# Loop order and waits of the adjacency gather on the tensor engine in a pipelined four-layer graph-network kernel

A Trainium2 kernel in raw Bass, reviewed for correctness before it was run.

## The reference

~~~python
import numpy as np
import jax
import jax.numpy as jnp
def _softmax(x, axis=-1):
    return jax.nn.softmax(x, axis=axis)
def _gelu(x):
    return jax.nn.gelu(x, approximate=True)
def _silu(x):
    return jax.nn.silu(x)
def _sigmoid(x):
    return jax.nn.sigmoid(x)
def _layernorm(x, axis=-1, eps=1e-05):
    m = jnp.mean(x, axis=axis, keepdims=True)
    v = jnp.var(x, axis=axis, keepdims=True)
    return (x - m) / jnp.sqrt(v + eps)
def _scatter_add(tgt, idx, src, axis=0):
    return tgt.at[idx].add(src)
def _segment_sum(src, seg, n):
    return jax.ops.segment_sum(src, seg, n)
kernel_name = 'mk_adj_resnorm_d4_adj_r2_f75899'
def setup_inputs(seed: int=0):
    np.random.seed(seed)
    _w = jnp.asarray
    def _rec_inputs():
        import jax
        import jax.numpy as jnp
        _gk = jax.random.key(seed)
        x = 7.22e-05 + 1 * jax.random.normal(jax.random.fold_in(_gk, 1), (16, 512, 256), jnp.float32)
        _a = jax.random.bernoulli(jax.random.fold_in(_gk, 2), 0.03125, (512, 512))
        _af = _a.astype(jnp.float32)
        adj = _af
        return (x, adj)
    x, adj = _rec_inputs()
    def _L0_gnn_setup():
        import jax, jax.numpy as jnp
        import numpy as np
        B, N, D = (8, 1024, 256)
        key = jax.random.key(seed)
        k1, k2, k3, k4, k5 = jax.random.split(key, 5)
        neuron_states = jax.random.normal(k1, (B, N, D), dtype=jnp.float32)
        adjacency = jax.random.randint(k2, (N, N), 0, 2).astype(jnp.float32)
        scale = 1.0 / np.sqrt(D)
        Wq = jax.random.normal(k3, (D, D), dtype=jnp.float32) * scale
        Wk = jax.random.normal(k4, (D, D), dtype=jnp.float32) * scale
        Wv = jax.random.normal(k5, (D, D), dtype=jnp.float32) * scale
        return {'neuron_states': neuron_states, 'adjacency': adjacency, 'Wq': Wq, 'Wk': Wk, 'Wv': Wv}
    _L0_gnn_all = _L0_gnn_setup()
    _L0_gnn_in = {k: v for k, v in _L0_gnn_all.items() if k in ('Wq', 'Wk', 'Wv')}
    del _L0_gnn_all
    def _L1_gnn_setup():
        import jax, jax.numpy as jnp
        import numpy as np
        B, N, F_IN, F_OUT = (16, 1024, 256, 256)
        key = jax.random.key(seed)
        k1, k2, k3 = jax.random.split(key, 3)
        x = jax.random.normal(k1, (B, N, F_IN), dtype=jnp.float32)
        adj = jax.random.uniform(k2, (N, N), dtype=jnp.float32)
        bound = np.sqrt(6.0 / F_OUT)
        weight = jax.random.uniform(k3, (F_IN, F_OUT), dtype=jnp.float32, minval=-bound, maxval=bound)
        bias = jnp.zeros((F_OUT,), dtype=jnp.float32)
        return {'x': x, 'adj': adj, 'weight': weight, 'bias': bias}
    _L1_gnn_all = _L1_gnn_setup()
    _L1_gnn_in = {k: v for k, v in _L1_gnn_all.items() if k in ('weight', 'bias')}
    del _L1_gnn_all
    def _L2_gnn_setup():
        import jax, jax.numpy as jnp
        import numpy as np
        B, N, D, T = (64, 128, 256, 3)
        def _lin(v, W, b):
            return jnp.einsum('...i,oi->...o', v, W) + b
        key = jax.random.key(seed)
        ks = jax.random.split(key, 12)
        s2 = 1.0 / np.sqrt(2 * D)
        s1 = 1.0 / np.sqrt(D)
        return {'x': jax.random.normal(ks[0], (B, N, D), jnp.float32), 'in_mat': jax.random.uniform(ks[1], (N, N), jnp.float32) / N, 'out_mat': jax.random.uniform(ks[2], (N, N), jnp.float32) / N, 'w3_w': jax.random.normal(ks[3], (D, 2 * D), jnp.float32) * s2, 'w3_b': jnp.zeros((D,), jnp.float32), 'u3_w': jax.random.normal(ks[4], (D, D), jnp.float32) * s1, 'u3_b': jnp.zeros((D,), jnp.float32), 'w4_w': jax.random.normal(ks[5], (D, 2 * D), jnp.float32) * s2, 'w4_b': jnp.zeros((D,), jnp.float32), 'w5_w': jax.random.normal(ks[6], (D, 2 * D), jnp.float32) * s2, 'w5_b': jnp.zeros((D,), jnp.float32), 'u5_w': jax.random.normal(ks[7], (D, D), jnp.float32) * s1, 'u5_b': jnp.zeros((D,), jnp.float32)}
    _L2_gnn_all = _L2_gnn_setup()
    _L2_gnn_in = {k: v for k, v in _L2_gnn_all.items() if k in ('w3_w', 'w3_b', 'u3_w', 'u3_b', 'w4_w', 'w4_b', 'w5_w', 'w5_b', 'u5_w', 'u5_b')}
    del _L2_gnn_all
    def _L3_gnn_setup():
        import jax, jax.numpy as jnp
        import numpy as np
        B, N, D, H = (4, 1024, 256, 8)
        HD = D // H
        key = jax.random.key(seed)
        ks = jax.random.split(key, 10)
        x = jax.random.normal(ks[0], (B, N, D), dtype=jnp.float32)
        adj = (jax.random.uniform(ks[1], (N, N)) < 0.1).astype(jnp.float32)
        s = 1.0 / np.sqrt(D)
        Wq = jax.random.normal(ks[2], (D, D), dtype=jnp.float32) * s
        Wk = jax.random.normal(ks[3], (D, D), dtype=jnp.float32) * s
        Wv = jax.random.normal(ks[4], (D, D), dtype=jnp.float32) * s
        Wo = jax.random.normal(ks[5], (D, D), dtype=jnp.float32) * s
        bq = jnp.zeros((D,), jnp.float32)
        bk = jnp.zeros((D,), jnp.float32)
        bv = jnp.zeros((D,), jnp.float32)
        bo = jnp.zeros((D,), jnp.float32)
        return {'x': x, 'adj': adj, 'Wq': Wq, 'bq': bq, 'Wk': Wk, 'bk': bk, 'Wv': Wv, 'bv': bv, 'Wo': Wo, 'bo': bo}
    _L3_gnn_all = _L3_gnn_setup()
    _L3_gnn_in = {k: v for k, v in _L3_gnn_all.items() if k in ('Wq', 'bq', 'Wk', 'bk', 'Wv', 'bv', 'Wo', 'bo')}
    del _L3_gnn_all
    return {'x': x, 'adj': adj, 'L0_gnn_Wq': _L0_gnn_in['Wq'], 'L0_gnn_Wk': _L0_gnn_in['Wk'], 'L0_gnn_Wv': _L0_gnn_in['Wv'], 'L1_gnn_weight': _L1_gnn_in['weight'], 'L1_gnn_bias': _L1_gnn_in['bias'], 'L2_gnn_w3_w': _L2_gnn_in['w3_w'], 'L2_gnn_w3_b': _L2_gnn_in['w3_b'], 'L2_gnn_u3_w': _L2_gnn_in['u3_w'], 'L2_gnn_u3_b': _L2_gnn_in['u3_b'], 'L2_gnn_w4_w': _L2_gnn_in['w4_w'], 'L2_gnn_w4_b': _L2_gnn_in['w4_b'], 'L2_gnn_w5_w': _L2_gnn_in['w5_w'], 'L2_gnn_w5_b': _L2_gnn_in['w5_b'], 'L2_gnn_u5_w': _L2_gnn_in['u5_w'], 'L2_gnn_u5_b': _L2_gnn_in['u5_b'], 'L3_gnn_Wq': _L3_gnn_in['Wq'], 'L3_gnn_bq': _L3_gnn_in['bq'], 'L3_gnn_Wk': _L3_gnn_in['Wk'], 'L3_gnn_bk': _L3_gnn_in['bk'], 'L3_gnn_Wv': _L3_gnn_in['Wv'], 'L3_gnn_bv': _L3_gnn_in['bv'], 'L3_gnn_Wo': _L3_gnn_in['Wo'], 'L3_gnn_bo': _L3_gnn_in['bo']}
def reference(x, adj, L0_gnn_Wq, L0_gnn_Wk, L0_gnn_Wv, L1_gnn_weight, L1_gnn_bias, L2_gnn_w3_w, L2_gnn_w3_b, L2_gnn_u3_w, L2_gnn_u3_b, L2_gnn_w4_w, L2_gnn_w4_b, L2_gnn_w5_w, L2_gnn_w5_b, L2_gnn_u5_w, L2_gnn_u5_b, L3_gnn_Wq, L3_gnn_bq, L3_gnn_Wk, L3_gnn_bk, L3_gnn_Wv, L3_gnn_bv, L3_gnn_Wo, L3_gnn_bo):
    import jax
    import jax.numpy as jnp
    def _L0_gnn_ref(neuron_states, adjacency, Wq, Wk, Wv):
        import jax, jax.numpy as jnp
        import numpy as np
        B, N, D = (8, 1024, 256)
        q = jnp.einsum('bnd,ed->bne', neuron_states, Wq)
        k = jnp.einsum('bnd,ed->bne', neuron_states, Wk)
        v = jnp.einsum('bnd,ed->bne', neuron_states, Wv)
        rel = jnp.einsum('bnd,bmd->bnm', q, k)
        rel = adjacency.T[None, :, :] * rel
        rel = rel / jnp.linalg.norm(rel, axis=2, keepdims=True)
        return jnp.einsum('bnm,bmd->bnd', rel, v)
    def _L1_gnn_ref(x, adj, weight, bias):
        import jax, jax.numpy as jnp
        import numpy as np
        B, N, F_IN, F_OUT = (16, 1024, 256, 256)
        deg = adj.sum(axis=1)
        deg_inv_sqrt = jnp.where(deg > 0, jax.lax.rsqrt(deg), 0.0)
        norm_adj = adj * deg_inv_sqrt[:, None] * deg_inv_sqrt[None, :]
        support = jnp.einsum('bni,io->bno', x, weight)
        output = jnp.einsum('nm,bmo->bno', norm_adj, support)
        return output + bias
    def _L2_gnn_ref(x, in_mat, out_mat, w3_w, w3_b, u3_w, u3_b, w4_w, w4_b, w5_w, w5_b, u5_w, u5_b):
        import jax, jax.numpy as jnp
        import numpy as np
        B, N, D, T = (64, 128, 256, 3)
        def _lin(v, W, b):
            return jnp.einsum('...i,oi->...o', v, W) + b
        h = x
        for _ in range(T):
            a_in = jnp.einsum('nm,bmd->bnd', in_mat, h)
            a_out = jnp.einsum('nm,bmd->bnd', out_mat, h)
            av = jnp.concatenate([a_in, a_out], axis=-1)
            z = jax.nn.sigmoid(_lin(av, w3_w, w3_b) + _lin(h, u3_w, u3_b))
            r = jax.nn.sigmoid(_lin(av, w4_w, w4_b) + _lin(h, u3_w, u3_b))
            hv = jnp.tanh(_lin(av, w5_w, w5_b) + _lin(r * h, u5_w, u5_b))
            h = (1.0 - z) * h + z * hv
        return h
    def _L3_gnn_ref(x, adj, Wq, bq, Wk, bk, Wv, bv, Wo, bo):
        import jax, jax.numpy as jnp
        import numpy as np
        B, N, D, H = (4, 1024, 256, 8)
        HD = D // H
        b, n, d = x.shape
        q = (x @ Wq + bq).reshape(b, n, H, HD)
        k = (x @ Wk + bk).reshape(b, n, H, HD)
        v = (x @ Wv + bv).reshape(b, n, H, HD)
        scores = jnp.einsum('bqhd,bkhd->bhqk', q, k) / jnp.sqrt(jnp.float32(HD))
        scores = scores + (1.0 - adj)[None, None, :, :] * -1000000000.0
        attn = jax.nn.softmax(scores, axis=-1)
        out = jnp.einsum('bhqk,bkhd->bqhd', attn, v).reshape(b, n, d)
        return out @ Wo + bo
    x = _layernorm(x + _L0_gnn_ref(x, adj, L0_gnn_Wq, L0_gnn_Wk, L0_gnn_Wv), axis=-1)
    x = _layernorm(x + _L1_gnn_ref(x, adj, L1_gnn_weight, L1_gnn_bias), axis=-1)
    x = _layernorm(x + _L2_gnn_ref(x, adj, adj, L2_gnn_w3_w, L2_gnn_w3_b, L2_gnn_u3_w, L2_gnn_u3_b, L2_gnn_w4_w, L2_gnn_w4_b, L2_gnn_w5_w, L2_gnn_w5_b, L2_gnn_u5_w, L2_gnn_u5_b), axis=-1)
    x = _layernorm(x + _L3_gnn_ref(x, adj, L3_gnn_Wq, L3_gnn_bq, L3_gnn_Wk, L3_gnn_bk, L3_gnn_Wv, L3_gnn_bv, L3_gnn_Wo, L3_gnn_bo), axis=-1)
    return x
_drawn_inputs = setup_inputs
def setup_inputs(seed=0):
    import zlib
    import numpy as np
    out = dict(_drawn_inputs(seed))
    spreads = {'L1_gnn_bias': (0.0, 0.1),
     'L2_gnn_w3_b': (0.0, 0.1),
     'L2_gnn_u3_b': (0.0, 0.267),
     'L2_gnn_w4_b': (0.0, 2.0),
     'L2_gnn_w5_b': (0.0, 0.1),
     'L2_gnn_u5_b': (0.0, 0.1),
     'L3_gnn_bq': (0.0, 0.279),
     'L3_gnn_bk': (0.0, 2.0),
     'L3_gnn_bv': (0.0, 0.1),
     'L3_gnn_bo': (0.0, 0.1)}
    factors = {}
    for name, (base, spread) in spreads.items():
        noise = np.random.default_rng([zlib.crc32(name.encode()), seed]).standard_normal(out[name].shape)
        drawn = base * np.exp(spread * noise) if base else spread * noise
        out[name] = jnp.asarray(drawn.astype(out[name].dtype))
    for name, factor in factors.items():
        out[name] = (out[name] * factor).astype(out[name].dtype)
    return out
~~~

## The kernel before

This version failed with a data race:

~~~text
PsumBankConflict: PSUM bank conflict (core 0): PE WRITE(ps) and the earlier Activation READ(ps) both use PSUM bank 1, partitions 0-31, and nothing orders them: the earlier instruction is Activation instruction #47 and engine PE is only synchronized with Activation instructions through #46. Two engines may not access one 2048-byte PSUM bank within the same 32-partition quadrant at the same time, reads included and whether or not their bytes overlap (here partitions 0-127 on Activation and 0-127 on PE): the bank is one single-ported RAM per partition and the hardware does not arbitrate. On trn2 the NEFF runs to completion and NRT reports TRAINIUM_NC_ERROR_TYPE_PSUM_COLLISION (NRT_EXEC_COMPLETED_WITH_ERR, code 1004), a colliding read can return corrupted data and a colliding Activation or DVE write is mostly dropped; measured for every pairing of a PE write, an Activation read or write and a DVE read or write in one block, clean across quadrants and across banks. Order the two with a semaphore wait, or put them on different banks. (neuron-cc's scheduler fences such pairs, in a pass concourse does not run; Tile serializes the accesses to each PSUM bank.)
Prior Instruction I-944 : ACT TensorCopy wait:S[hn_ps]>=2 out=[dt.float32r@ra_set+512:[[16384, 128], [1, 512]]] in=[dt.float32@ps_set+512:[[4096, 128], [1, 512]]]  update:S[hn_h]++1
[cut]
~~~

Parts that the change does not touch are left out, as marked.

~~~python
import numpy as np
from contextlib import ExitStack
import concourse.bass as bass
from concourse import mybir
F32 = mybir.dt.float32
F32R = mybir.dt.float32r
ALU = mybir.AluOpType
ACT = mybir.ActivationFunctionType
AX = mybir.AxisListType
P = 128
STEPS = 3
HEADS = 8
EPS = 1e-5
NEG = 1.0e9
def gnn_stack(nc, x, x_t, adj, wq0, wk0, wv0, w1, b1, w3, bw3, u3, bu3, w4, bw4, w5, bw5, u5, bu5,
              wq, bq, wk, bk, wv, bv, wo, bo, out):
    B, N, D = x.shape
    NT = N // P
    DT = D // P
    HD = D // HEADS
    UNIT = 2 * DT * N
    CHUNKS = 16
    TILES = 2 * CHUNKS
    RING = 10
    SLOTS = 6
    assert NT * D == DT * N and HD == 32 and N == 512 and D == 256
    xv = x.rearrange("b (t p) d -> b p t d", p=P)
    xtv = x_t.rearrange("b (t p) n -> b p t n", p=P)
    ov = out.rearrange("b (t p) d -> b p t d", p=P)
    with ExitStack() as ctx:
        def sb(name, shape, dt=F32):
            return ctx.enter_context(nc.sbuf_tensor(name, shape, dt))
        def sem(name):
            return ctx.enter_context(nc.semaphore(name))
        adj_n = sb("adj_n", [P, NT, N])
        mask = sb("mask", [P, NT, N])
        adjT = sb("adjT", [P, 2, NT, N], F32R)
        wnames = ["g0", "wv0", "w1", "w4", "wd", "w5", "u3", "u5", "wq", "wk", "wv", "wo"]
        W = {n: sb(f"W_{n}", [P, 2, DT, D], F32R) for n in wnames}
# ... lines 40 to 73 left out
        H, L = 0, 1
        XNS = rview(0, NT, D)
        HTS = rview(1, DT, N)
        AB0 = rview(2, DT, N)
        AB1 = rview(3, DT, N)
        UB, RELH, RELL = HTS, whole(3), whole(2)
        SRC = rview(4, 4, N, units=2)
        OT = rview(4, DT, N)
        STK = rview(6, 2, N, units=2)
        X3T = rview(7, DT, N)
        SC = fview(0, RING, N)
        X4 = fview(0, NT, D)
        LATER = RING * N
        REL = fview(LATER, NT, N)
        hT = fview(LATER, DT, N)
        tr = thv = fview(LATER + DT * N, DT, N)
        XS = fview(LATER + DT * N, NT, D)
        tz = fview(LATER + 2 * DT * N, DT, N)
        XIN = fview(LATER + 2 * DT * N, NT, D)
        XT = fview(LATER + 3 * DT * N, DT, N)
        xg, x3 = xn[:, 0], xn[:, 1]
        ps = ctx.enter_context(nc.psum_tensor("ps", [P, 8, N], F32))
        PT_BANK, O_BANK = 6, 7
        QK_BANK = (6, 7, 4, 5)
        CHAIN_G, CHAIN_T, CHAIN_O = 2 * 6 + 2 + 8 * STEPS, 4, 4
# ... lines 99 to 102 left out
        def half(c):
            return slice(2 * c, 2 * c + 2)
        adj_in = sem("adj_loaded"); w0_in = sem("layer_0_weights_loaded"); w2_in = sem("layer_2_weights_loaded")
        w3_in = sem("other_weights_loaded"); c_set = sem("setup_dve_chain")
        VIA_PSUM = ["g0", "wv0", "w4", "wd", "w5", "u3", "u5"]
        WT_BANK = [4, 5, 6, 7, 0, 1, 2]
        DIRECT = ["w1", "wk", "wv", "wo", "wq"]
        s_act = sem("setup_act"); s_dve = sem("setup_dve"); s_pe = sem("setup_pe"); s_pool = sem("setup_pool")
        NW, ND = len(VIA_PSUM), len(DIRECT)
# ... lines 112 to 167 left out
        def _(sp):
# ... lines 169 to 185 left out
            def body(i, t, o):
# ... lines 187 to 194 left out
                if t is not None:
                    for n in range(HEADS):
# ... lines 197 to 204 left out
                        r = slot * HD
                        for c, parts in enumerate((slice(0, 3, 2), slice(1, 4, 2), slice(0, 4, 3), slice(1, 3, 1))):
                            sp.dma_start(f32(STK[c * HD:(c + 1) * HD, slot, :, :]),
                                         f32(SRC[r:r + HD, gr, parts, :])).then_inc(stk[slot], 16)
# ... lines 209 to 217 left out
        def _(gp):
# ... lines 219 to 240 left out
            def split_x(i):
                gp.wait_ge(x_in, 16 * i + 16)
                if not (isinstance(i, int) and i == 0):
                    gp.wait_ge(a_ps, i * 6)
                settle(gp, "pool")
# ... lines 246 to 273 left out
            def body(i, t, o):
# ... lines 275 to 294 left out
                if t is not None:
                    for k in range(1, 5):
                        probabilities(t, k)
                    gp.wait_ge(x3_ps, t * 2 + 2)
                    if isinstance(t, int) and t == 0:
                        gp.wait_ge(s_dve, biases + 1)
                    add_row(x3, crow, xc_r)
# ... lines 302 to 307 left out
        def _(act):
# ... lines 309 to 312 left out
            for s in range(NT):
                act.wait_ge(s_pe, adjT_ps + s + 1)
                copy(adjT[:, H, s], ps[:, s, :]).then_inc(s_act, 1)
            for k, name in enumerate(VIA_PSUM):
                if k == 2:
# ... lines 318 to 320 left out
            act.wait_ge(s_dve, adjT_l + NT)
            nc.scalar.activation(REL, f32(adjT[:, L]), ACT.Abs, accum_out=inexact[:, 0:1]).then_inc(s_act, 1)
            act.wait_ge(w3_in, 16 * W3_LOADS)
            for name in DIRECT:
# ... lines 325 to 327 left out
            def body(i, t, o):
                first = isinstance(i, int) and i == 0
                def prob_copy(b, k, c):
                    if k >= SLOTS:
                        act.wait_ge(pv, b * 4 + ((k - SLOTS) // 4 + 1))
                    elif o is not None and k < 4:
                        act.wait_ge(pv, o * 4 + 4)
                    act.wait_ge(pt_ps, b * TILES + (2 * k + c + 1))
# ... lines 336 to 341 left out
                def out_hi(b, gr):
                    act.wait_ge(pv, b * 4 + (2 * gr + 2))
                    copy(OT[:, H, gr], ps[:, O_BANK, :]).then_inc(ot_h, 1)
                def tiles_hi(dst, b, ready, signal):
                    for d in range(DT):
                        act.wait_ge(ready, i * 2 + (d + 1))
                        copy(dst[:, H, d], ps[:, b + d]).then_inc(signal, 1)
                def y_hi(d):
# ... lines 350 to 371 left out
                if t is not None:
# ... lines 373 to 375 left out
                    for k in range(4):
                        act.wait_ge(qk_ps, t * 4 + (k + 1))
                        if isinstance(t, int) and t == 0:
                            act.wait_ge(s_dve, biases + 1)
                        nc.scalar.activation(SRC[:, k // 2, 2 * (k % 2)], ps[:, QK_BANK[k]], ACT.Identity,
# ... lines 381 to 411 left out
                for j in range(STEPS):
                    A, B_, C, E = [4 * (j + 1) + k for k in range(4)]
# ... lines 414 to 466 left out
        def _(dve):
            TT, STT, TS = nc.vector.tensor_tensor, nc.vector.scalar_tensor_tensor, nc.vector.tensor_scalar
# ... lines 469 to 478 left out
            for s in range(NT):
                dve.wait_ge(s_act, adjT_h + s + 1)
                TT(adjT[:, L, s], ps[:, s, :], f32(adjT[:, H, s]), ALU.subtract).then_inc(s_dve, 1)
            dve.wait_ge(w2_in, 16 * 5)
            prep(TT(st4[:, :, 0:D], st4[:, :, 0:D], st4[:, :, D:2 * D], ALU.add))
# ... lines 484 to 516 left out
            def body(i, t, o):
                first = isinstance(i, int) and i == 0
                count = {"g": 0, "t": 0, "o": 0}
                chains = {"g": (c_g, i, CHAIN_G), "t": (c_t, t, CHAIN_T), "o": (c_o, o, CHAIN_O)}
# ... lines 521 to 546 left out
                def statistics(which, x, k, sums):
# ... lines 548 to 552 left out
                    for c in range(2):
                        variance(which, k, c, marks[c])
                def tile_lo(dst, b, d, ready, value, signal):
                    dve.wait_ge(ready, value)
                    TT(dst[:, L, d], ps[:, b + d], f32(dst[:, H, d]), ALU.subtract).then_inc(signal, 1)
                def out_lo(b, gr):
                    dve.wait_ge(ot_h, b * 2 + (gr + 1))
                    TT(OT[:, L, gr], ps[:, O_BANK, :], f32(OT[:, H, gr]), ALU.subtract).then_inc(ot_l, 1)
                def masked(k):
                    if k == 0 and o is not None:
                        dve.wait_ge(out_done, 16 * o + 16)
                    if k == 0 and isinstance(t, int) and t == 0:
                        dve.wait_ge(s_pool, mask_r + 1)
                    for u in range(2):
                        s = 2 * k + u
                        dve.wait_ge(sc_ps, t * TILES + (s + 1))
                        settle(dve, "dve")
                        nc.vector.tensor_tensor_reduce(
                            out=SC[:, s % RING], in0=ps[:, 4 + u], in1=mask[:, 2 * (k % 8 // 4) + u], scale=-1.0,
                            scalar=3.0e38, op0=ALU.add, op1=ALU.min, accum_out=nmax[:, s:s + 1]).then_inc(ttr, 1)
                def rel_of(c):
                    dve.wait_ge(s_ps, i * 2 + (c + 1))
                    TT(REL[:, half(c)], pair(2 * c), adj_n[:, half(c)], ALU.mult).then_inc(rel_f, 1)
                def rel_lo(c):
                    dve.wait_ge(s_ps, i * 2 + 2)
                    dve.wait_ge(rel_h, i * 2 + (c + 1))
                    TT(RELL[:, half(c)], REL[:, half(c)], f32(RELH[:, half(c)]), ALU.subtract).then_inc(rel_l, 1)
                if t is not None:
                    sums = []
                    for c in range(2):
                        dve.wait_ge(tp_ps, t * 6 + (4 + c + 1))
                        TT(xg[:, half(c)], natural(0)[:, half(c)], xg[:, half(c)], ALU.add).then_inc(x3a, 1)
                if i is not None:
                    tile_lo(AB0, 2, 0, y_h, i * 2 + 1, y_l)
                if t is not None:
                    dve.wait_ge(x3a, t * 2 + 2)
                    n0, n1 = stats_of("t", xg, 2, 0), stats_of("t", xg, 2, 1)
                if i is not None:
                    tile_lo(AB0, 2, 1, y_h, i * 2 + 2, y_l)
                if t is not None:
                    n0, n1 = aggregate("t", 2, 0, n0), aggregate("t", 2, 1, n1)
                    variance("t", 2, 0, n0)
                    variance("t", 2, 1, n1)
                if i is not None:
                    rel_of(0)
                if o is not None:
                    out_lo(o, 1)
                if i is not None:
                    rel_of(1)
                    rel_lo(0)
                    rel_lo(1)
                if o is not None:
                    dve.wait_ge(yo_ps, o * 2 + 2)
                    dve.wait_ge(xc_r, o + 1)
                    TT(X4, natural(4), x3, ALU.add).then_inc(x4a, 1)
                if t is not None:
                    normalize(x3, xg, 2, 0, t)
                    normalize(x3, xg, 2, 1, t, x3_r)
                if i is not None:
                    tile_lo(UB, 0, 0, u_h, i * 2 + 1, u_l)
                    tile_lo(UB, 0, 1, u_h, i * 2 + 2, u_l)
                if t is not None:
                    for d in range(DT):
                        tile_lo(X3T, 4, d, x3_h, t * 2 + (d + 1), x3_l)
                if o is not None:
                    dve.wait_ge(x4a, o + 1)
                    n0, n1 = stats_of("o", X4, 3, 0), stats_of("o", X4, 3, 1)
                    n0, n1 = aggregate("o", 3, 0, n0), aggregate("o", 3, 1, n1)
                    variance("o", 3, 0, n0)
                    variance("o", 3, 1, n1)
                if i is not None:
                    dve.wait_ge(ssq_ps, i + 1)
                    nc.vector.tensor_copy(ssq[:, :], ps[:, 0, 0:NT]).then_inc(ssq_c, 1)
                if o is not None:
                    normalize(X4, X4, 3, 0, o)
                    normalize(X4, X4, 3, 1, o, x4_r)
                if i is not None:
                    dve.wait_ge(rn_r, i + 1)
                    if first:
                        dve.wait_ge(s_pool, wd_l + ND)
                    sums = []
                    for c in range(2):
                        dve.wait_ge(o_ps, i * 2 + (c + 1))
                        for s in (2 * c, 2 * c + 1):
                            ins = STT(xg[:, s], natural(2)[:, s], rnorm[:, s:s + 1], XIN[:, s], ALU.mult, ALU.add)
                        sums.append(mark("g", ins))
                    statistics("g", xg, 0, sums)
                def qk_lo(k):
                    dve.wait_ge(qk_h, t * 4 + (k + 1))
                    STT(SRC[:, k // 2, 2 * (k % 2) + L], ps[:, QK_BANK[k]], cols[:, (BQ, BK)[k % 2], k // 2:k // 2 + 1],
                        f32(SRC[:, k // 2, 2 * (k % 2)]), ALU.add, ALU.subtract).then_inc(qk_l, 1)
                if t is not None:
                    qk_lo(0)
                    qk_lo(1)
                if i is not None:
                    for c in range(2):
                        dve.wait_ge(ln_r[0], i * 2 + (c + 1))
                        n = mark("g", TT(rsd[:, half(c)], rstd[:, 0, half(c)], dinv[:, half(c)], ALU.mult))
                        after("g", n)
                        for s in (2 * c, 2 * c + 1):
                            ins = TS(XS[:, s], xg[:, s], mv[:, 0, s, 0:1], rsd[:, s:s + 1], ALU.subtract, ALU.mult)
                        ins.then_inc(x1s_f, 1)
                    for c in range(2):
                        dve.wait_ge(x1s_h, i * 2 + (c + 1))
                        TT(XNS[:, L, half(c)], XS[:, half(c)], f32(XNS[:, H, half(c)]), ALU.subtract).then_inc(x1s_l, 1)
                    normalize(xg, xg, 0, 0, i)
                    normalize(xg, xg, 0, 1, i, x1_r)
                if t is not None:
                    qk_lo(2)
                    qk_lo(3)
                if i is not None:
                    for d in range(DT):
                        tile_lo(AB0, 0, d, t_h, i * 2 + (d + 1), t_l)
                if t is not None:
                    masked(0)
                if i is not None:
                    dve.wait_ge(xb_r, i + 1)
                    sums = []
                    for c in range(2):
                        dve.wait_ge(o1_ps, i * 2 + (c + 1))
                        for s in (2 * c, 2 * c + 1):
                            ins = STT(xg[:, s], natural(2)[:, s], dinv[:, s:s + 1], xg[:, s], ALU.mult, ALU.add)
                        sums.append(mark("g", ins))
                    statistics("g", xg, 1, sums)
                if t is not None:
                    masked(1)
                if i is not None:
                    normalize(xg, xg, 1, 0, i, x2_r)
                    normalize(xg, xg, 1, 1, i, x2_r)
                    for c in range(2):
                        dve.wait_ge(xn_h, i * 6 + (c + 1))
                        TT(XNS[:, L, half(c)], xg[:, half(c)], f32(XNS[:, H, half(c)]), ALU.subtract).then_inc(xn_l, 1)
                if t is not None:
                    masked(2)
                    masked(3)
                if i is not None:
                    for d in range(DT):
                        dve.wait_ge(hT_h, i * 6 + (d + 1))
                        TT(HTS[:, L, d], hT[:, d], f32(HTS[:, H, d]), ALU.subtract).then_inc(hT_l, 1)
                for j in range(STEPS):
                    A, B_, C, E = [4 * (j + 1) + k for k in range(4)]
                    if i is not None:
                        m = i * 6 + 2 * j
                        for d in range(DT):
                            tile_lo(AB0, 0, d, a_h, m + (d + 1), a_l)
                    if t is not None:
                        masked(A)
                    if i is not None:
                        for d in range(DT):
                            dve.wait_ge(r_t, m + (d + 1))
                            after("g", mark("g", STT(tr[:, d], tr[:, d], 1.0, hT[:, d], ALU.add, ALU.mult)))
                            after("g", mark("g", nc.vector.tensor_copy(AB1[:, H, d], tr[:, d])))
                            TT(AB1[:, L, d], tr[:, d], f32(AB1[:, H, d]), ALU.subtract).then_inc(rh_l, 1)
                    if t is not None:
                        masked(B_)
                        if j == 2:
                            out_lo(t, 0)
                        masked(C)
                        masked(E)
                    if i is not None:
                        for d in range(DT):
                            dve.wait_ge(v_t, m + (d + 1))
                            after("g", mark("g", TT(thv[:, d], thv[:, d], hT[:, d], ALU.subtract)))
                            dve.wait_ge(z_t, m + (d + 1))
                            after("g", mark("g", STT(tz[:, d], tz[:, d], 1.0, thv[:, d], ALU.add, ALU.mult)))
                            STT(hT[:, d], tz[:, d], 0.5, hT[:, d], ALU.mult, ALU.add).then_inc(h_f, 1)
                        if j < STEPS - 1:
                            for d in range(DT):
                                dve.wait_ge(hT_h, m + (2 + d + 1))
                                TT(HTS[:, L, d], hT[:, d], f32(HTS[:, H, d]), ALU.subtract).then_inc(hT_l, 1)
                            for c in range(2):
                                dve.wait_ge(xn_h, m + (2 + c + 1))
                                TT(XNS[:, L, half(c)], natural(0)[:, half(c)], f32(XNS[:, H, half(c)]),
                                   ALU.subtract).then_inc(xn_l, 1)
                for which, (s, b, per) in chains.items():
                    assert b is None or count[which] == per, (which, count[which])
            passes(dve, body)
        @block.tensor
        def _(pe):
            mm = nc.tensor.matmul
            def mm3(dst, w_h, w_l, m_h, m_l, first, last, again=False):
                mm(dst, w_h, m_h, start=first, stop=False, skip_group_check=again)
                mm(dst, w_l, m_h, start=False, stop=False, skip_group_check=again)
                return mm(dst, w_h, m_l, start=False, stop=last, skip_group_check=again)
            def block_of(b, w, src, q, d, first, last, again=False):
                c = slice(q * P, (q + 1) * P)
                return mm3(ps[:, b + q, :], w[:, H, d, c], w[:, L, d, c], src[:, H, d], src[:, L, d],
                           first, last, again)
            def natural_tiles(b, src, w, c, signal):
                for s in (2 * c, 2 * c + 1):
                    cols_s = slice(s * P, (s + 1) * P)
                    for d in range(DT):
                        ins = mm3(natural(b)[:, s], src[:, H, d, cols_s], src[:, L, d, cols_s], w[:, H, d], w[:, L, d],
                                  d == 0, d == DT - 1)
                if signal is not None:
                    ins.then_inc(signal, 1)
                return ins
            def gather(xs, ready, value, signal):
                for s in range(NT):
                    if s % 2 == 0:
                        pe.wait_ge(ready, value + s // 2)
                    for q in range(DT):
                        c = slice(q * P, (q + 1) * P)
                        mm(ps[:, q, :], xs[:, H, s, c], adjT[:, H, s], start=s == 0, stop=False)
                        if s < NT - 1:
                            mm(ps[:, q, :], xs[:, L, s, c], adjT[:, H, s], start=False, stop=False)
                with pe.If(lo_words > 0):
                    for q in range(DT):
                        for s in range(NT):
                            mm(ps[:, q, :], xs[:, H, s, q * P:(q + 1) * P], adjT[:, L, s], start=False, stop=False)
                for q in range(DT):
                    mm(ps[:, q, :], xs[:, L, NT - 1, q * P:(q + 1) * P], adjT[:, H, NT - 1],
                       start=False, stop=True).then_inc(signal, 1)
            pe.wait_ge(s_pool, consts + 5)
            pe.wait_ge(adj_in, 16)
            for s in range(NT):
                for r in range(NT):
                    ins = nc.tensor.transpose(ps[:, s, r * P:(r + 1) * P], adj_n[:, r, s * P:(s + 1) * P],
                                              ident[:, :])
                ins.then_inc(s_pe, 1)
            pe.wait_ge(w0_in, 16 * 3)
            for d in range(DT):
                for e in range(DT):
                    ins = mm(ps[:, WT_BANK[0], d * D:(d + 1) * D], stq0[:, e, d * P:(d + 1) * P], stk0[:, e, :],
                             start=e == 0, stop=e == DT - 1)
            ins.then_inc(s_pe, 1)
            for k, src in enumerate((stv0, st4, st3, st5, stu3, stu5), 1):
                if k >= 2:
                    pe.wait_ge(s_dve, w2_sum + min(k - 1, 4))
                if k >= 4:
                    pe.wait_ge(s_dve, adjT_l + k - 3)
                for d in range(DT):
                    for q in range(DT):
                        ins = nc.tensor.transpose(ps[:, WT_BANK[k], d * D + q * P:d * D + (q + 1) * P],
                                                  src[:, q, d * P:(d + 1) * P], ident[:, :])
                ins.then_inc(s_pe, 1)
            pe.wait_ge(s_dve, wt_l + NW)
            pe.wait_ge(s_dve, lo_flag + 1)
            mm(ps[0:1, 4, 0:1], inexact[:, 1:2], ones1[:, :], start=True, stop=True).then_inc(s_pe, 1)
            pe.wait_ge(s_dve, bv_r + 1)
            for d in range(DT):
                ins = mm(ps[:, 5, 0:D], bvb[:, d, :], sto[:, d, :], start=d == 0, stop=d == DT - 1)
            ins.then_inc(s_pe, 1)
            pe.wait_ge(s_dve, flag + 1)
            lo_words = pe.value_load(any_lo[0:1, 0:1])
            def body(i, t, o):
                first = isinstance(i, int) and i == 0
                def score(k):
                    slot = k % 4
                    if k % 4 == slot and k % 8 < 4:
                        pe.wait_ge(stk[slot], t * 128 + 64 * (k // 8 + 1))
                    for u in range(2):
                        if k == 0:
                            pe.wait_ge(qk_l, t * 4 + (3 + u))
                        else:
                            pe.wait_ge(ttr, t * TILES + (2 * k - 1 + u))
                        q = 2 * (k % 8 // 4) + u
                        mm(ps[:, 4 + u, :], STK[:, slot, 0, q * P:(q + 1) * P], STK[:, slot, 1, :],
                           start=True, stop=True).then_inc(sc_ps, 1)
                def back(b, k, c):
                    if c == 0:
                        pe.wait_ge(nrm, b * TILES + (2 * k + 2))
                    if k == 0 and c == 0:
                        pe.wait_ge(vv_r, b + 1)
                    else:
                        pe.wait_ge(pt_c, b * TILES + (2 * k + c))
                    dst = ps[:, PT_BANK, :].rearrange("p (a b) -> p a b", a=2)
                    for a in range(2):
                        for u in range(2):
                            kt = 2 * c + a
                            ins = nc.tensor.transpose(dst[:, a, u * P:(u + 1) * P],
                                                      SC[:, (2 * k + u) % RING, kt * P:(kt + 1) * P], ident[:, :])
                    ins.then_inc(pt_ps, 1)
                def values(b, m):
                    gr, hf = m // 2, m % 2
                    pe.wait_ge(pt_c, b * TILES + 8 * (m + 1))
                    if m == 2:
                        pe.wait_ge(ot_l, b * 2 + 1)
                    for kt in range(NT):
                        for e in range(4):
                            head = gr * 4 + e
                            ins = mm(ps[e * HD:(e + 1) * HD, O_BANK, hf * 2 * P:(hf + 1) * 2 * P],
                                     vf[:, kt, head * HD:(head + 1) * HD], pT[:, (4 * m + e) % SLOTS, kt],
                                     start=kt == 0, stop=kt == NT - 1)
                    ins.then_inc(pv, 1)
                def y_of(q):
                    for d in range(DT):
                        ins = block_of(2, W["g0"], HTS, q, d, d == 0, d == DT - 1)
                    ins.then_inc(y_ps, 1)
                def gram(s):
                    c = slice(s * P, (s + 1) * P)
                    for d in range(DT):
                        if s == 0:
                            pe.wait_ge(y_l, i * 2 + (d + 1))
                        ins = mm3(ps[:, s, :], HTS[:, H, d, c], HTS[:, L, d, c], AB0[:, H, d], AB0[:, L, d],
                                  d == 0, d == DT - 1)
                    return ins
                if i is not None:
                    pe.wait_ge(xT_l, i + 1)
                    if not first:
                        pe.wait_ge(z_t, i * 6)
                    y_of(0)
                if o is not None:
                    back(o, 15, 0)
                if i is not None:
                    y_of(1)
                if o is not None:
                    back(o, 15, 1)
                if i is not None:
                    if not first:
                        pe.wait_ge(x3a, i * 2)
                    gram(0)
                    gram(1).then_inc(s_ps, 1)
                if o is not None:
                    values(o, 3)
                if i is not None:
                    gram(2)
                    gram(3).then_inc(s_ps, 1)
                if o is not None:
                    pe.wait_ge(ot_l, o * 2 + 2)
                    natural_tiles(4, OT, W["wo"], 0, yo_ps)
                    natural_tiles(4, OT, W["wo"], 1, yo_ps)
                if i is not None:
                    pe.wait_ge(xs_l, i + 1)
                    for s in range(NT):
                        if s % 2 == 0:
                            pe.wait_ge(rel_l, i * 2 + (s // 2 + 1))
                        for q in range(DT):
                            c = slice(q * P, (q + 1) * P)
                            ins = mm3(ps[:, q, :], XNS[:, H, s, c], XNS[:, L, s, c], RELH[:, s], RELL[:, s],
                                      s == 0, s == NT - 1)
                            if s == NT - 1:
                                ins.then_inc(u_ps, 1)
                if t is not None:
                    if o is not None:
                        pe.wait_ge(x4a, o + 1)
                    pe.wait_ge(x3_r, t + 1)
                    for d in range(DT):
                        for s in range(NT):
                            ins = nc.tensor.transpose(ps[:, 4 + d, s * P:(s + 1) * P], x3[:, s, d * P:(d + 1) * P],
                                                      ident[:, :])
                        ins.then_inc(x3_ps, 1)
                if i is not None:
                    pe.wait_ge(u_l, i * 2 + 2)
                    natural_tiles(2, UB, W["wv0"], 0, o_ps)
                    pe.wait_ge(sq_s, i * (NT - 1) + (NT - 1))
                    for s in range(NT):
                        ins = mm(ps[:, 0, s:s + 1], REL[:, 0, s * P:(s + 1) * P], ones1[:, :], start=True, stop=True)
                    ins.then_inc(ssq_ps, 1)
                    natural_tiles(2, UB, W["wv0"], 1, o_ps)
                if t is not None:
                    pe.wait_ge(x3_l, t * 2 + 2)
                    if isinstance(t, int) and t == 0:
                        pe.wait_ge(s_pool, wd_l + ND)
                    for k in range(4):
                        w, c = W[("wq", "wk")[k % 2]], slice(k // 2 * P, (k // 2 + 1) * P)
                        for d in range(DT):
                            ins = mm3(ps[:, QK_BANK[k], :], w[:, H, d, c], w[:, L, d, c], X3T[:, H, d], X3T[:, L, d],
                                      d == 0, d == DT - 1)
                        ins.then_inc(qk_ps, 1)
                if i is not None:
                    pe.wait_ge(ssq_c, i + 1)
                    gather(XNS, x1s_l, i * 2 + 1, t_ps)
                if t is not None:
                    score(0)
                if i is not None:
                    if first:
                        pe.wait_ge(s_pool, wd_l + ND)
                    pe.wait_ge(t_l, i * 2 + 2)
                    natural_tiles(2, AB0, W["w1"], 0, o1_ps)
                    natural_tiles(2, AB0, W["w1"], 1, o1_ps)
                if t is not None:
                    score(1)
                    pe.wait_ge(qk_l, t * 4 + 2)
                    natural_tiles(6, X3T, W["wv"], 0, None)
                    natural_tiles(6, X3T, W["wv"], 1, vv_ps)
                    score(2)
                    back(t, 0, 0)
                    score(3)
                    back(t, 0, 1)
                    back(t, 1, 0)
                    back(t, 1, 1)
                if i is not None:
                    for s in range(NT):
                        if s % 2 == 0:
                            pe.wait_ge(x2_r, i * 2 + (s // 2 + 1))
                        for d in range(DT):
                            ins = nc.tensor.transpose(ps[:, 2 + d, s * P:(s + 1) * P], xg[:, s, d * P:(d + 1) * P],
                                                      ident[:, :])
                            if s == NT - 1:
                                ins.then_inc(hT_ps, 1)
                if t is not None:
                    back(t, 2, 0)
                def u3_of(j):
                    if j > 0:
                        pe.wait_ge(z_t, i * 6 + 2 * j)
                    for d in range(DT):
                        pe.wait_ge(hT_l, i * 6 + (2 * j + d + 1))
                        for q in range(DT):
                            block_of(2, W["u3"], HTS, q, d, d == 0, False)
                for j in range(STEPS):
                    A, B_, C, E = [4 * (j + 1) + k for k in range(4)]
# ... lines 955 to 965 left out
                    if i is not None:
                        if j == 0:
                            u3_of(j)
                        for d in range(DT):
                            pe.wait_ge(a_l, m + (d + 1))
                            for q in range(DT):
                                ins = block_of(2, W["w4"], AB0, q, d, False, d == DT - 1)
                                if d == DT - 1:
                                    ins.then_inc(r_ps, 1)
# ... lines 975 to 977 left out
                    if i is not None:
                        pe.wait_ge(a_l, m + 2)
                        for d in range(DT):
                            for q in range(DT):
                                block_of(0, W["w5"], AB0, q, d, d == 0, False)
                    if t is not None:
                        back(t, A, 0)
                        score(C)
                    if i is not None:
                        for q in range(DT):
                            pe.wait_ge(r_t, m + (q + 1))
                            for d in range(DT):
                                ins = block_of(2, W["wd"], AB0, q, d, False, d == DT - 1, True)
                            ins.then_inc(z_ps, 1)
                    if t is not None:
                        back(t, A, 1)
                        score(E)
                    for d in range(DT):
                        if i is not None:
                            pe.wait_ge(rh_l, m + (d + 1))
                            for q in range(DT):
                                ins = block_of(0, W["u5"], AB1, q, d, False, d == DT - 1)
                                if d == DT - 1:
                                    ins.then_inc(v_ps, 1)
# ... lines 1002 to 1007 left out
                    for d in range(DT):
                        if i is not None:
                            pe.wait_ge(h_f, m + (d + 1))
                            for s in range(NT):
                                ins = nc.tensor.transpose(natural(0)[:, s, d * P:(d + 1) * P],
                                                          hT[:, d, s * P:(s + 1) * P], ident[:, :])
                                if d == DT - 1 and s % 2 == 1:
                                    ins.then_inc(tp_ps, 1)
                        if t is not None:
                            back(t, C, d)
            passes(pe, body)
_INS = ["x", "x_T", "adj", "L0_gnn_Wq", "L0_gnn_Wk", "L0_gnn_Wv", "L1_gnn_weight", "L1_gnn_bias",
# ... lines 1020 to 1022 left out
def kernel(**inputs):
    import concourse.bacc as bacc
    from concourse.bass_utils import run_bass_kernel_spmd
    nc = bacc.Bacc("TRN2", target_bir_lowering=False, num_devices=1, dynamic_dma_scratch_size=2048)
    laid = {"x_T": np.asarray(inputs["x"]).transpose(0, 2, 1)}
    arrays, args = {}, []
    for name in _INS:
        a = np.ascontiguousarray(laid.get(name, inputs.get(name)))
        arrays[f"in_{name}"] = a
        args.append(nc.dram_tensor(f"in_{name}", a.shape, mybir.dt.from_np(a.dtype), kind="ExternalInput").ap())
    shape = tuple(inputs["x"].shape)
    args.append(nc.dram_tensor("out_0", shape, F32, kind="ExternalOutput").ap())
# ... lines 1035 to 1038 left out
~~~

## The change

`gather` multiplies the split node features (`XNS`, high and low words) by the transposed adjacency and accumulates feature-major results in PSUM banks 0 and 1. Those banks may still hold the transposed state, which the Activation engine and DVE are copying out half by half. The new order handles two node tiles per bank at a time. It opens bank 0 when the first half is ready and bank 1 only when the second half has been evacuated, so PE still starts early and does not touch a bank that is being read.

~~~diff
--- before.py
+++ after.py
@@ -747,16 +747,18 @@
                 if signal is not None:
                     ins.then_inc(signal, 1)
                 return ins
             def gather(xs, ready, value, signal):
-                for s in range(NT):
-                    if s % 2 == 0:
-                        pe.wait_ge(ready, value + s // 2)
+                for c in range(2):
+                    pe.wait_ge(ready, value + c)
                     for q in range(DT):
-                        c = slice(q * P, (q + 1) * P)
-                        mm(ps[:, q, :], xs[:, H, s, c], adjT[:, H, s], start=s == 0, stop=False)
-                        if s < NT - 1:
-                            mm(ps[:, q, :], xs[:, L, s, c], adjT[:, H, s], start=False, stop=False)
+                        if c == 0 and q == 1:
+                            pe.wait_ge(ready, value + 1)
+                        for s in (2 * c, 2 * c + 1):
+                            part = slice(q * P, (q + 1) * P)
+                            mm(ps[:, q, :], xs[:, H, s, part], adjT[:, H, s], start=s == 0, stop=False)
+                            if s < NT - 1:
+                                mm(ps[:, q, :], xs[:, L, s, part], adjT[:, H, s], start=False, stop=False)
                 with pe.If(lo_words > 0):
                     for q in range(DT):
                         for s in range(NT):
                             mm(ps[:, q, :], xs[:, H, s, q * P:(q + 1) * P], adjT[:, L, s], start=False, stop=False)
~~~

## The check

The check is the build for the chip, then a run in the instruction-level simulator with its race detector on. The run must end, and the outputs must be finite and agree with the reference within bounds. The ways it can end:

A. it passes
B. a data race: two accesses to the same memory (SBUF, PSUM or DRAM) that nothing orders, a PSUM bank conflict among them
C. a semaphore race: a wait that different increments can meet, or an increment or clear that is not ordered with a wait and can change what the wait sees
D. deadlock or hang: instructions wait on each other for ever, whether the build finds the cycle, the simulator stops, or the run times out
E. NaN or inf turns up in an output or on the way
F. wrong values: finite, but they differ from the reference by more than the check allows
G. a read of memory that was never written or still holds another tile's data, or an access out of bounds
H. the build refuses the kernel: no space, an operand or instruction that the hardware rules do not allow, or a check of the builder such as low-precision accumulation
I. the chip stops the program with an error

## The review, before the run

**The reported conflict (highest risk).** At the end of step j, PE transposes `hT` into `natural(0)`, where `half(0)` is bank 0 and `half(1)` is bank 1. `tp_ps` rises once per half. ACT copies each half to `XNS[:, H]` and raises `xn_h`. DVE then waits for `xn_h`, reads the same bank and raises `xn_l`. The failing ACT instruction reads `ps_set+512`, which is bank 1.

The old loop waited for `value` only and then wrote q=0 and q=1. Its write to bank 1 could therefore meet the read of `half(1)`. The Trainium skill's PSUM page says that two engines on one bank and quadrant collide, reads included.

**New order, i=0, j=1.** The visible counts imply `value` = 3 (m+1 with m=2).
- c=0, q=0 waits `xn_l >= 3`. DVE's bank-0 read is done, and ACT's read is done because DVE waited `xn_h >= 3`. PE writes bank 0 only.
- c=0, q=1 waits `value + 1` = 4. DVE's bank-1 read is done, and through `xn_h >= 4` so is the ACT copy that was reported. PE writes bank 1 only after this.
- c=1 waits for 4 again, which is already met.

`xn_l` rises twice before the steps and twice after each of j=0 and j=1, so six times per sample. This matches the `i * 6` base. Step 2 waits for 5 and 6 in the same way.

**The other caller.** `gather(XNS, x1s_l, i * 2 + 1, t_ps)` waits for 2i+1 and 2i+2, and DVE raises `x1s_l` twice per sample. Bank 0 was last read for `ssq`, covered by `ssq_c`. The earlier u tiles in banks 0 and 1 are covered by `u_l, i * 2 + 2`.

**Deadlock.** The wait for `value + 1` existed before at s=2. It now sits a few matmuls earlier in the PE stream, and none of the matmuls it moved across raises a semaphore. The producers of the second half need only `tp_ps` or earlier work already issued by PE. No new cycle arises.

**Semaphores.** Each `ready` semaphore is raised by DVE alone, in order. The repeated wait changes no count. `signal` still rises once per q in the last loop, so `t_ps` and `a_ps` keep two increments per call.

**Accumulation.** For each bank the sequence is still s0 H, s0 L, s1 H, s1 L, s2 H, s2 L, s3 H, the optional low-adjacency terms, then s3 L with `stop=True`. `start` is set only at s=0, once per bank. One bank's start cannot clear the other, since the skill's PSUM page limits the clear to the bank written. The sum order per bank is unchanged, so the numerics are too.

**Indices.** `part` replaces the slice once called `c`, and `c` is now the half. `(2 * c, 2 * c + 1)` covers all four tiles exactly once. Operands of c=0 need the first half and those of c=1 the second, and both are waited for.

**Neighbours checked.**
- `w5` writes banks 0 and 1 after `a_l, m + 2`. Safe.
- `gram(0)` and `gram(1)` wait for `x3a, i * 2`, which covers the last step's transposed state. Safe.
- `u3_of` for j>0 writes banks 2 and 3 after both `z_t`. Safe.
- The d=0 transposes write bank 1 after the first `h_f`. Whether ACT's second tanh read precedes the first `z_t` is in code not shown, but the failing run passed that point at j=0 and later steps repeat it.
- Attention stages use banks 4 to 7, disjoint from this change. `score(0)` waits for `qk_l` 3 and 4 for banks 4 and 5.

**Least trusted place.** The steady trips with `t` and `o` live were not reached by the failing run. The hidden SP, Pool and ACT waits there guard reused regions such as `SRC`/`OT` and `STK`/`X3T`. Nothing visible is wrong, and the change does not touch them.

Chances: A 0.80, B 0.09, C 0.02, D 0.03, E 0.01, F 0.03, G 0.01, H 0.01, I 0.00.

Forecast: A.

## The result

The version failed with a data race.

~~~text
RaceCondition: Single-core race (core 0)
WRITE(xn) without proper synchronization with prior op READ(xn) which is DVE instruction #356, but this WRITE is only synchronized with DVE instructions through #353.
Prior Instruction I-2539 : DVE TensorTensor wait:S[x3_plus_const]>=R[DVE_tmp_2466] out=[dt.float32@fa_set:[[9216, 128], [1, 1024]]] in=[dt.float32@ps_set+2048:[[4096, 128], [1, 1024]], dt.float32@xn_set+1024:[[2048, 128], [1, 1024]]] op=AluOpType.add  update:S[x4_summed]++1
Current Instruction I-2543 : DVE TensorScalarPtr wait:S[rstd_of_norm_2]>=R[DVE_tmp_2540] out=[dt.float32@xn_set+1024:[[2048, 128], [1, 256]]] in=[dt.float32@xn_set:[[2048, 128], [1, 256]], dt.float32@mv_set+16:[[32, 128], [1, 1]], dt.float32@rstd_set+8:[[16, 128], [1, 1]]] op0=AluOpType.subtract reverse0=False op1=AluOpType.mult reverse1=False apply_transpose=False is_tensor_scalar_addr=False is_scalar_tensor_tensor=False is_tensor_tensor_scan=False negate_second_output=False 
~~~

## The repair

A later version passed the same check. Against the failing version:

~~~diff
--- before.py
+++ after.py
@@ -600,18 +600,20 @@
                 if i is not None:
                     rel_of(1)
                     rel_lo(0)
                     rel_lo(1)
                 if o is not None:
                     dve.wait_ge(yo_ps, o * 2 + 2)
                     dve.wait_ge(xc_r, o + 1)
                     TT(X4, natural(4), x3, ALU.add).then_inc(x4a, 1)
                 if t is not None:
+                    if o is not None:
+                        dve.wait_ge(x4a, o + 1)
                     normalize(x3, xg, 2, 0, t)
                     normalize(x3, xg, 2, 1, t, x3_r)
                 if i is not None:
                     tile_lo(UB, 0, 0, u_h, i * 2 + 1, u_l)
                     tile_lo(UB, 0, 1, u_h, i * 2 + 2, u_l)
                 if t is not None:
                     for d in range(DT):
                         tile_lo(X3T, 4, d, x3_h, t * 2 + (d + 1), x3_l)
                 if o is not None:
~~~

## Why

**The fault.** It lies in the DVE program, in lines that the change does not touch:

- `TT(X4, natural(4), x3, ALU.add).then_inc(x4a, 1)`, under `if o is not None:`
- `normalize(x3, xg, 2, 0, t)`, under `if t is not None:`, directly after it.

The add reads all of `x3` for the sample in stage `o`. The normalise then overwrites `x3` for the sample in stage `t`. There is one `x3`, because `xg, x3 = xn[:, 0], xn[:, 1]`, and it is used again with no wait for the read to finish.

**Matching the tool's operands.**
- The prior instruction reads `ps_set+2048`. That is bank 4 (4 × 512), which is `natural(4)`.
- It also reads `xn_set+1024` over 1024 elements, which is the whole of `x3`. It raises `x4_summed`, so it is the `x4a` add.
- The current instruction writes 256 elements at `xn_set+1024`, tile 0 of `x3`, and reads `xn_set`, tile 0 of `xg`.
- Its statistics sit at `mv_set+16` and `rstd_set+8`, which fit norm 2 with four tiles per norm. So it is the first write of `normalize(x3, xg, 2, 0, t)`.

**Why nothing orders them.** The one wait that the tool prints on the normalise is for `rstd_of_norm_2`. The DVE work behind that value, `variance("t", 2, 0, n0)` and `variance("t", 2, 1, n1)`, is issued before `rel_of(0)` and so before the add. The waits in front of the add, `yo_ps` and `xc_r`, can vouch only for earlier DVE work.

The semaphore that would order the pair is `x4a`. Its only printed wait on DVE before the repair, `dve.wait_ge(x4a, o + 1)`, comes later, ahead of `stats_of("o", X4, 3, 0)`.

The tool therefore finds DVE synchronised through #353 while the read is #356. If only compute instructions are numbered, the three before the add are `rel_lo(1)`, `rel_lo(0)` and `rel_of(1)`. #353 would then be `rel_of(1)`, covered through `rel_h`. That fits a trip in which `i`, `t` and `o` are all live, but the numbering rule is not shown.

**Why it shows only now.** The pair needs `t` and `o` live together. The earlier version stopped at a PSUM conflict on bank 1 before reaching such a trip. This run got past that place without the bank conflict being reported, which supports the reordered `gather`. The change exposed an older fault and did not create it.

**The repair.** It puts `if o is not None:` and `dve.wait_ge(x4a, o + 1)` in front of the two `normalize(x3, ...)` calls. The add raises `x4a` once per sample, so `o + 1` means that the add of this trip has completed, its read of `x3` included.

This is a real ordering of the write after the read, so it cures the race rather than hiding it. It cannot block for ever on its own account, because the add stands earlier in the same DVE stream and depends on nothing after the new wait. Both added lines belong to the cure, and the later `x4a` wait is now redundant on trips with `t` live.

**Not settled.** The body of `normalize` and the engine that raises `rstd_of_norm_2` are in lines left out. The exact trip number is not given.

## On a chip

Nothing shown settles whether the chip would be harmed. The Trainium skill's VectorE page measures stale data for an unsynchronised read after a write on the same engine, not for a write after a read as here. By the printed access patterns both instructions step forward and this write covers the quarter of `x3` that the add reads first, so damage looks unlikely, but that is an inference and not run.

## The review in hindsight

The review closed the reported bank conflict correctly, and this run did not report it again. It missed the fault at "Nothing visible is wrong, and the change does not touch them." It had just said that trips with `t` and `o` live "were not reached by the failing run", so no run vouched for them. It then pointed to hidden SP, Pool and ACT waits and did not walk the DVE stream, most of whose body is printed.

The printed lines of that stream point to the fault before any run. `TT(X4, natural(4), x3, ALU.add)` is followed at once by `normalize(x3, xg, 2, 0, t)`. The only printed wait for `x4a` on DVE stands further down, before `stats_of("o", X4, 3, 0)`. The body of `normalize` is left out, but `x3` must be its output, since PE waits for `x3_r` and transposes `x3`.

The code also shows that same-engine order is not taken for granted: `dve.wait_ge(x3a, t * 2 + 2)` guards DVE's own earlier writes to `xg`. Giving A 0.80 treated the repair of the first reported fault as the repair of the last one.

## What to carry to other kernels

A run that stops at its first race says nothing about the trips after it. When a change cures that race, walk the stages that become live only later, in untouched code too. In a software pipeline, for each buffer shared by two stages, find the last read by the older sample and the first write by the newer one, and name the semaphore wait between them. Do this even when both are compute instructions on DVE, since the race detector does not accept program order there. A semaphore that exists but is waited for only further down orders nothing in between.
